# A change to a kernel

A Trainium2 kernel in Tile for eight cores. Each change is traced through the code before it is run; then its result is given, and at the end why.

## The reference

~~~python
import numpy as np
import jax
import jax.numpy as jnp
def _softmax(x, axis=-1):
    return jax.nn.softmax(x, axis=axis)
def _gelu(x):
    return jax.nn.gelu(x, approximate=True)
def _silu(x):
    return jax.nn.silu(x)
def _sigmoid(x):
    return jax.nn.sigmoid(x)
def _layernorm(x, axis=-1, eps=1e-05):
    m = jnp.mean(x, axis=axis, keepdims=True)
    v = jnp.var(x, axis=axis, keepdims=True)
    return (x - m) / jnp.sqrt(v + eps)
def _scatter_add(tgt, idx, src, axis=0):
    return tgt.at[idx].add(src)
def _segment_sum(src, seg, n):
    return jax.ops.segment_sum(src, seg, n)
kernel_name = 'mk_adj_preln_d2_adj_r2_287347'
def setup_float32(seed: int=0):
    np.random.seed(seed)
    _w = jnp.asarray
    def _rec_inputs():
        import jax
        import jax.numpy as jnp
        _gk = jax.random.key(0)
        x = -0.0005207 + 1.001 * jax.random.normal(jax.random.fold_in(_gk, 1), (4096, 128), jnp.float32)
        _w = (1.0 + jnp.arange(4096, dtype=jnp.float32)) ** (-0.5)
        _w = _w / _w.mean()
        _pij = jnp.clip(0.000488281 * _w[:, None] * _w[None, :], 0.0, 1.0)
        _a = jax.random.uniform(jax.random.fold_in(_gk, 2), (4096, 4096)) < _pij
        _af = _a.astype(jnp.float32)
        adj = _af
        return (x, adj)
    x, adj = _rec_inputs()
    def _L0_gnn_setup():
        import jax, jax.numpy as jnp
        import numpy as np
        NEG_INF = -9000000000000000.0
        NEG_SLOPE = 0.2
        key = jax.random.key(0)
        k1, k2, k3, k4 = jax.random.split(key, 4)
        N, d_in, d_out = (4096, 128, 128)
        x = jax.random.normal(k1, (N, d_in), dtype=jnp.float32)
        adj = jax.random.randint(k2, (N, N), 0, 2).astype(jnp.float32)
        W = jax.random.normal(k3, (d_in, d_out), dtype=jnp.float32) * (1.0 / np.sqrt(d_in))
        a = jax.random.normal(k4, (2 * d_out,), dtype=jnp.float32) * (1.0 / np.sqrt(2 * d_out))
        return {'x': x, 'adj': adj, 'W': W, 'a': a}
    _L0_gnn_all = _L0_gnn_setup()
    _L0_gnn_in = {k: v for k, v in _L0_gnn_all.items() if k in ('W', 'a')}
    del _L0_gnn_all
    def _L1_gnn_setup():
        import jax, jax.numpy as jnp
        import numpy as np
        N = 4096
        D = 128
        CUTOFF = 1.0
        MU = 1.0
        SIGMA = 0.5
        def sensitivity(r, mu, sigma):
            return jnp.exp(-(1.0 / r - 1.0 / mu) ** 2 / (2.0 * sigma * sigma))
        key = jax.random.key(0)
        k_z, k_d, k_w = jax.random.split(key, 3)
        z = jax.random.normal(k_z, (N, D), dtype=jnp.float32)
        dist_matrix = jax.random.uniform(k_d, (N, N), dtype=jnp.float32) * 2.0 + 0.05
        W = jax.random.normal(k_w, (D, D), dtype=jnp.float32)
        B = jnp.zeros((D,), dtype=jnp.float32)
        return {'z': z, 'dist_matrix': dist_matrix, 'W': W, 'B': B}
    _L1_gnn_all = _L1_gnn_setup()
    _L1_gnn_in = {k: v for k, v in _L1_gnn_all.items() if k in ('W', 'B')}
    del _L1_gnn_all
    return {'x': x, 'adj': adj, 'L0_gnn_W': _L0_gnn_in['W'], 'L0_gnn_a': _L0_gnn_in['a'], 'L1_gnn_W': _L1_gnn_in['W'], 'L1_gnn_B': _L1_gnn_in['B']}
def reference_float32(x, adj, L0_gnn_W, L0_gnn_a, L1_gnn_W, L1_gnn_B):
    import jax
    import jax.numpy as jnp
    def _L0_gnn_ref(x, adj, W, a):
        import jax, jax.numpy as jnp
        import numpy as np
        NEG_INF = -9000000000000000.0
        NEG_SLOPE = 0.2
        d_out = W.shape[1]
        Wh = x @ W
        e_src = Wh @ a[:d_out]
        e_dst = Wh @ a[d_out:]
        e = jax.nn.leaky_relu(e_src[:, None] + e_dst[None, :], NEG_SLOPE)
        N = Wh.shape[0]
        mask = (adj > 0) | jnp.eye(N, dtype=bool)
        e = jnp.where(mask, e, NEG_INF)
        alpha = jax.nn.softmax(e, axis=1)
        h = alpha @ Wh
        return h
    def _L1_gnn_ref(z, dist_matrix, W, B):
        import jax, jax.numpy as jnp
        import numpy as np
        N = 4096
        D = 128
        CUTOFF = 1.0
        MU = 1.0
        SIGMA = 0.5
        def sensitivity(r, mu, sigma):
            return jnp.exp(-(1.0 / r - 1.0 / mu) ** 2 / (2.0 * sigma * sigma))
        msg = z @ W + B
        sens = sensitivity(dist_matrix, MU, SIGMA)
        weights = jnp.where(dist_matrix < CUTOFF, sens, 0.0)
        return weights @ msg
    h = jnp.maximum(_layernorm(x, axis=-1), 0.0)
    x = x + _L0_gnn_ref(h, adj, L0_gnn_W, L0_gnn_a)
    h = jnp.maximum(_layernorm(x, axis=-1), 0.0)
    x = x + _L1_gnn_ref(h, adj, L1_gnn_W, L1_gnn_B)
    return x
_drawn_inputs = setup_float32
def setup_float32(seed=0):
    import zlib
    import numpy as np
    out = dict(_drawn_inputs(seed))
    spreads = {'L1_gnn_B': (0.0, 0.1)}
    factors = {}
    for name, (base, spread) in spreads.items():
        noise = np.random.default_rng([zlib.crc32(name.encode()), seed]).standard_normal(out[name].shape)
        drawn = base * np.exp(spread * noise) if base else spread * noise
        out[name] = jnp.asarray(drawn.astype(out[name].dtype))
    for name, factor in factors.items():
        out[name] = (out[name] * factor).astype(out[name].dtype)
    return out
def setup_inputs():
    return {k: jnp.asarray(v).astype(jnp.bfloat16) for k, v in setup_float32(0).items()}
def reference(**inputs):
    out = reference_float32(**{k: v.astype(jnp.float32) for k, v in inputs.items()})
    return jax.tree.map(lambda v: v.astype(jnp.bfloat16), out)
~~~

## The kernel

This version passes the check below.

~~~python
import math
from concourse import bass, mybir
from concourse.libnrt import PhysicalAddress, get_dma_mask_from_physical, logical_to_physical_core_id
BF = mybir.dt.bfloat16
F32 = mybir.dt.float32
F16 = mybir.dt.float16
I16 = mybir.dt.int16
I32 = mybir.dt.int32
ALU = mybir.AluOpType
ACT = mybir.ActivationFunctionType
ENG = mybir.EngineType
RG = [list(range(8))]
CORES = ("core_a", "core_b", "hbm")
EPS = 1e-5
NEG10 = -14080
PAY = 130
BOUND = 30.0
F_MAX = math.exp(40.0)
GUARD = (ENG.DVE, ENG.PE, ENG.Pool)
HEAT, WARM = 9, 4
NEWT_CLAMP, NEWT_C, NEWT_S = -14976, 8.53125, 0.05505395
DERF = math.sqrt(math.pi) / 2
LN_EXP_SET = 6
def input_shard_spec():
    return {"x": (CORES, None), "adj": (CORES, None)}
def after(tc, ins, dep):
    tc.add_manual_dep(
        ins.ins, dep.ins.name,
        mybir.DependencyInfo(mybir.DependencyClass.Sync, mybir.DependencyReason.DATA), reason="dma order",
    )
def kernel(tc, ins, outs):
    nc = tc.nc
    x, adj, W0, a0, W1, B1 = (ins[k] for k in ("x", "adj", "L0_gnn_W", "L0_gnn_a", "L1_gnn_W", "L1_gnn_B"))
    out = outs[0]
    pid = nc.sync.partition_id()
    with (
        tc.sbuf_pool(name="const", bufs=1) as cp,
        tc.sbuf_pool(name="big", bufs=1) as bp,
        tc.sbuf_pool(name="work", bufs=3) as gp,
        tc.sbuf_pool(name="guard", bufs=1) as fp,
        tc.psum_pool(name="tr", bufs=1) as trp,
        tc.psum_pool(name="acc", bufs=1) as accp,
        tc.manual_schedule(engines={ENG.DVE, ENG.Activation, ENG.PE, ENG.SP, ENG.Pool}),
    ):
        x_sb = cp.tile([128, 4, 128], BF, name="x_sb")
        nc.sync.dma_start(out=x_sb[:], in_=x[:, :].rearrange("(p b) d -> p b d", b=4))
        w0_sb = cp.tile([128, 128], BF, name="w0_sb")
        nc.scalar.dma_start(out=w0_sb[:], in_=W0[:, :])
        a_bc = cp.tile([128, 256], BF, name="a_bc")
        nc.sync.dma_start(out=a_bc[:], in_=a0[:].unsqueeze(0).to_broadcast([128, 256]))
        nc.scalar.add_instruction(
            mybir.InstLoadActFuncSet(
                name=nc.get_next_instruction_name(), act_func_set_id=LN_EXP_SET, engine=ENG.Activation, ins=[], outs=[]
            )
        )
        adj_sb = bp.tile([128, 8, 4, 512], BF, name="adj_sb")
        adj_v = adj[:, :].rearrange("(p b) (c j) -> c p b j", b=4, c=8)
        for c in range(3):
            nc.sync.dma_start(out=adj_sb[:, c], in_=adj_v[c])
        ident = cp.tile([128, 128], BF, name="ident")
        nc.gpsimd.memset(ident[:], 0.0)
        nc.gpsimd.affine_select(
            out=ident[:], in_=ident[:], compare_op=ALU.not_equal, fill=1.0, base=0,
            pattern=[[-1, 128]], channel_multiplier=1,
        )
        mhalf = cp.tile([128, 4], F32, name="mhalf")
        nc.vector.memset(mhalf[:], -0.5)
        ones = cp.tile([128, 128], BF, name="ones")
        nc.vector.memset(ones[:], 1.0)
        ones4 = cp.tile([128, 512], BF, name="ones4")
        nc.vector.memset(ones4[:], 1.0)
        junk_ps = accp.tile([128, 512], F32, name="acc1")
        for k in range(HEAT):
            nc.tensor.matmul(
                junk_ps[:], lhsT=ones[:], rhs=ones4[:], start=(k == 0), stop=(k == HEAT - 1)
            )
        yT = bp.tile([128, 32, 512], F16, name="yT")
        wT = yT[:].bitcast(BF)
        tn = ("trA", "trC", "trB")
        rt = {}
        def tiles(c, halves=(0, 1)):
            if c not in rt:
                rt[c] = trp.tile([128, 4, 4, 128], BF, name=tn[c % 3])
            for h in halves:
                for u in (2 * h, 2 * h + 1):
                    for ib in range(4):
                        blk = adj_sb[:, c, ib].rearrange("p (q e) -> p e q", e=4)[:, u]
                        nc.tensor.transpose(rt[c][:, u, ib], blk, ident[:])
        def ln(c, us=slice(0, 4)):
            nc.scalar.activation(
                out=yT[:, 4 * c + us.start:4 * c + us.stop].rearrange("p u i -> p (u i)"),
                in_=rt[c][:, us].rearrange("p u b i -> p (u b i)"), func=ACT.Ln, bias=1e-18,
            )
        def clip(c):
            ysl = yT[:, 4 * c:4 * c + 4]
            nc.vector.tensor_scalar(
                out=ysl.bitcast(I16), in0=ysl.bitcast(I16), scalar1=NEG10, scalar2=None, op0=ALU.min
            )
        def exp(c):
            ysl = yT[:, 4 * c:4 * c + 4]
            nc.scalar.activation(out=ysl, in_=ysl, func=ACT.Exp, scale=-1.0)
        def derf(c):
            nc.scalar.activation(
                out=wT[:, 4 * c:4 * c + 4], in_=yT[:, 4 * c:4 * c + 4],
                func=ACT.Derivative_Erf, scale=math.sqrt(2.0), bias=-math.sqrt(2.0),
            )
        ident16 = cp.tile([128, 128], F16, name="ident16")
        nc.gpsimd.tensor_copy(ident16[:], ident[:])
        nu, ne = {}, {}
        def newt_a(c):
            nu[c] = cp.tile([128, 4, 512], BF, name=f"nu{c}")
            ne[c] = cp.tile([128, 4, 512], F16, name=f"ne{c}")
            nc.vector.tensor_scalar(
                out=nu[c][:].bitcast(I16), in0=adj_sb[:, c].bitcast(I16), scalar1=-1.0, scalar2=float(NEWT_CLAMP),
                op0=ALU.mult, op1=ALU.min,
            )
            for h in range(2):
                hs = slice(2 * h, 2 * h + 2)
                nc.gpsimd.tensor_tensor(out=ne[c][:, hs], in0=adj_sb[:, c, hs], in1=nu[c][:, hs], op=ALU.mult)
        def newt_b(c):
            for h in range(2):
                e = ne[c][:, 2 * h:2 * h + 2]
                nc.gpsimd.tensor_scalar(out=e, in0=e, scalar1=1.0, scalar2=NEWT_C, op0=ALU.mult, op1=ALU.add)
                nc.gpsimd.tensor_tensor(out=e, in0=e, in1=nu[c][:, 2 * h:2 * h + 2], op=ALU.mult)
        def newt_s(c):
            for h in range(2):
                e = ne[c][:, 2 * h:2 * h + 2]
                nc.gpsimd.tensor_scalar(out=e, in0=e, scalar1=NEWT_S, scalar2=1.0, op0=ALU.mult, op1=ALU.add)
        def newt_c(c):
            v = ne[c][:].bitcast(I16)
            nc.vector.tensor_scalar(out=v, in0=v, scalar1=NEG10, scalar2=None, op0=ALU.min)
        def newt_t(c, tag):
            pt = trp.tile([128, 4, 4, 128], F16, name=tag)
            for u in range(4):
                for ib in range(4):
                    blk = ne[c][:, ib].rearrange("p (q e) -> p e q", e=4)[:, u]
                    nc.tensor.transpose(pt[:, u, ib], blk, ident16[:])
            return pt
        def newt_w(c, pt, parts=1):
            n = 4 // parts
            for k in range(0, 4, n):
                nc.scalar.activation(
                    out=wT[:, 4 * c:4 * c + 4, k * 128:(k + n) * 128],
                    in_=pt[:, :, k:k + n].rearrange("p u b i -> p u (b i)"),
                    func=ACT.Derivative_Erf, scale=math.sqrt(2.0),
                )
        st0 = cp.tile([128, 4, 6], F32, name="st0")
        mv0 = cp.tile([128, 4, 2], F32, name="mv0")
        rs0 = cp.tile([128, 4], F32, name="rs0")
        for b in range(4):
            nc.vector.bn_stats(st0[:, b], x_sb[:, b])
        for b in range(4):
            nc.vector.bn_aggr(mv0[:, b], st0[:, b])
        nc.scalar.activation(out=rs0[:], in_=mv0[:, :, 1], func=ACT.Ln, bias=EPS)
        nc.scalar.activation(out=rs0[:], in_=rs0[:], func=ACT.Exp, scale=-0.5)
        wa = cp.tile([128, 2], F32, name="wa")
        junk = cp.tile([128, 2, 128], F32, name="junk")
        for k in range(2):
            nc.vector.scalar_tensor_tensor(
                out=junk[:, k], in0=w0_sb[:], scalar=1.0, in1=a_bc[:, k * 128:(k + 1) * 128],
                op0=ALU.mult, op1=ALU.mult, accum_out=wa[:, k:k + 1],
            )
        wab = cp.tile([128, 2], BF, name="wab")
        nc.vector.tensor_copy(wab[:], wa[:])
        hn0 = cp.tile([128, 4, 128], BF, name="hn0")
        for b in range(4):
            nc.vector.tensor_scalar(
                out=hn0[:, b], in0=x_sb[:, b], scalar1=mv0[:, b, 0:1], scalar2=rs0[:, b:b + 1],
                op0=ALU.subtract, op1=ALU.mult,
            )
        wsrc = cp.tile([128, 128], BF, name="wsrc")
        nc.vector.tensor_scalar(out=wsrc[:], in0=ones[:], scalar1=wa[:, 0:1], scalar2=None, op0=ALU.mult)
        pt_sd = accp.tile([128, 512], F32, name="acc0")
        pt0 = pt_sd[:, 0:256].bitcast(BF).rearrange("p (b i) -> p b i", b=4)
        sd = pt_sd[:, 256:264].rearrange("p (b k) -> p b k", b=4)
        for b in range(4):
            nc.tensor.transpose(pt0[:, b], hn0[:, b], ident[:])
        hT = cp.tile([128, 4, 128], BF, name="hT")
        nc.vector.tensor_scalar(out=hT[:], in0=pt0, scalar1=0.0, scalar2=None, op0=ALU.max)
        for b in range(4):
            nc.tensor.matmul(sd[:, b], lhsT=hT[:, b], rhs=wab[:], start=(b == 0), stop=(b == 3))
        wh = accp.tile([128, 4, 128], F32, name="acc1")
        s_ps = trp.tile([128, 512], F32, name="trB")
        for b in range(4):
            nc.tensor.matmul(wh[:, b], lhsT=hT[:, b], rhs=w0_sb[:], start=(b == 0), stop=(b == 3))
        nc.tensor.matmul(s_ps[:], lhsT=wsrc[:], rhs=hT[:].rearrange("p b i -> p (b i)"), start=True, stop=True)
        tiles(0)
        F_exp = cp.tile([128, 4], F32, name="F_exp")
        F_own = cp.tile([128, 4], F32, name="F_own")
        d_own = cp.tile([128, 4], F32, name="d_own")
        D_bc = cp.tile([128, 512], BF, name="D_bc")
        mine = cp.tile([128, 4, PAY], BF, name="mine")
        nc.gpsimd.memset(mine[:, :, 129:130], 0.0)
        qd = cp.tile([128, 4, 2], F32, name="qd")
        nc.scalar.activation(out=qd[:, :, 0], in_=sd[:, :, 1], func=ACT.Exp, scale=0.8, bias=-0.8 * BOUND)
        nc.scalar.activation(out=qd[:, :, 1], in_=sd[:, :, 1], func=ACT.Copy)
        nc.scalar.activation(out=F_exp[:], in_=sd[:, :, 1], func=ACT.Exp, scale=0.2)
        for dst in (F_own[:], mine[:, :, 128]):
            nc.vector.tensor_scalar(
                out=dst, in0=F_exp[:], scalar1=1.0 / F_MAX, scalar2=F_MAX, op0=ALU.max, op1=ALU.min
            )
        sent = nc.vector.tensor_tensor(
            out=mine[:, :, 0:128], in0=wh[:], in1=F_own[:].unsqueeze(2).to_broadcast([128, 4, 128]), op=ALU.mult
        )
        every = cp.tile([128, 8, 4, PAY], BF, name="every")
        eqd = cp.tile([128, 8, 4, 2], F32, name="eqd")
        ev_f = every[:].rearrange("p r b f -> p r (b f)")
        eqd_f = eqd[:].rearrange("p r b f -> p r (b f)")
        with tc.collective(replica_groups=RG, shared_outs=[eqd_f, ev_f], sems=2) as cc:
            inc0 = cc.remote_dma_broadcast_einops(
                eqd_f, qd[:].rearrange("p b f -> p (b f)"), remote_sem=cc.sems[0], repeat="R p f -> S p R f"
            )
            inc1 = cc.remote_dma_broadcast_einops(
                ev_f, mine[:].rearrange("p b f -> p (b f)"), remote_sem=cc.sems[1], repeat="R p f -> S p R f"
            )
            cc.wait_inc(cc.sems[0], inc0, acquire=[eqd_f])
            cc.wait_inc(cc.sems[1], inc1, acquire=[ev_f])
        nc.scalar.activation(out=D_bc[:], in_=s_ps[:], func=ACT.Exp, scale=-0.8, bias=-0.8 * BOUND)
        nc.scalar.activation(out=d_own[:], in_=sd[:, :, 0], func=ACT.Exp, scale=-0.8, bias=-0.8 * BOUND)
        def hold(dma):
            after(tc, dma, sent)
        hold(nc.sync.dma_start(out=adj_sb[:, 3], in_=adj_v[3]))
        dgl = cp.tile([128, 4], BF, name="dgl")
        with nc.allow_non_contiguous_dma(reason="diagonal"):
            nc.sync.dma_start(
                out=dgl[:].unsqueeze(2),
                in_=bass.AP(tensor=adj.tensor if hasattr(adj, "tensor") else adj, offset=pid * 512,
                            ap=[[4 * 4096 + 4, 128], [4097, 4], [1, 1]]),
            )
        for c in range(4, 8):
            nc.sync.dma_start(out=adj_sb[:, c], in_=adj_v[c])
        w1_sb = cp.tile([128, 128], BF, name="w1_sb")
        nc.sync.dma_start(out=w1_sb[:], in_=W1[:, :])
        b_bc = cp.tile([128, 128], BF, name="b_bc")
        nc.sync.dma_start(out=b_bc[:], in_=B1[:].unsqueeze(0).to_broadcast([128, 128]))
        h2 = cp.tile([128, 4, PAY], BF, name="h2")
        nc.gpsimd.memset(h2[:, :, 128:130], 1.0)
        gq = cp.tile([128, 4], F32, name="gq")
        cd = cp.tile([128, 4], F32, name="cd")
        cdiag = cp.tile([128, 4, 128], BF, name="cdiag")
        acc = []
        gts = {}
        s_own = cp.tile([128, 4], F32, name="s_own")
        nc.scalar.activation(out=s_own[:], in_=sd[:, :, 0], func=ACT.Copy)
        ones36 = cp.tile([128, 36], F32, name="ones36")
        nc.gpsimd.memset(ones36[:], 1.0)
        cnt = cp.tile([128, 1], F32, name="cnt")
        over = cp.tile([128, 36], F32, name="over")
        flag = cp.tile([1, 1], I32, name="flag")
        def guard():
            for src, o in ((eqd[:, :, :, 1].rearrange("p r b -> p (r b)"), slice(0, 32)), (s_own[:], slice(32, 36))):
                nc.vector.tensor_tensor(out=over[:, o], in0=src, in1=src, op=ALU.mult)
            nc.vector.scalar_tensor_tensor(
                out=over[:], in0=over[:], scalar=BOUND * BOUND, in1=ones36[:], op0=ALU.is_gt, op1=ALU.mult, accum_out=cnt[:]
            )
            total = pt_sd[0:1, 300:301]
            nc.tensor.matmul(total, lhsT=cnt[:], rhs=ones36[:, 0:1], start=True, stop=True)
            clip(0)
            nc.vector.tensor_copy(flag[:], total)
            acc.extend(accp.tile([128, 2, 129], F32, name=f"acc{g}") for g in range(2))
        def vec(t, between=None):
            gts[t] = gp.tile([128, 4, 512], BF, name="gt")
            for u in range(4):
                nc.vector.tensor_scalar(
                    out=gts[t][:, u], in0=D_bc[:], scalar1=eqd[:, t, u, 0:1], scalar2=None, op0=ALU.max
                )
            if between is not None:
                between()
            for h in range(2):
                hs = slice(2 * h, 2 * h + 2)
                g2 = gts[t][:, hs].rearrange("p u i -> p (u i)")
                nc.vector.tensor_tensor(
                    out=g2, in0=g2, in1=rt[t][:, hs].rearrange("p u b i -> p (u b i)").bitcast(I16), op=ALU.min
                )
        def amm(t, blocks=range(4), us=range(4)):
            for u in us:
                for b in blocks:
                    nc.tensor.matmul(
                        acc[b // 2][:, b % 2], lhsT=gts[t][:, u, b * 128:(b + 1) * 128], rhs=every[:, t, u, 0:129],
                        start=(t == 0 and u == 0 and b % 2 == 0), stop=(t == 7 and u == 3 and b % 2 == 1),
                    )
        ln(0)
        newt_a(1)
        tiles(2)
        tiles(1)
        ln(2)
        nc.vector.tensor_tensor(out=gq[:], in0=qd[:, :, 0], in1=d_own[:], op=ALU.max)
        vec(0, guard)
        exp(0)
        amm(0)
        rv = nc.values_load(
            flag[0:1, 0:1], engines=GUARD, min_val=0, max_val=128 * 36,
            skip_runtime_bounds_check_because="a count of at most 36 in each of 128 partitions",
        )
        newt_b(1)
        newt_s(1)
        vec(1, lambda: clip(2))
        exp(2)
        tiles(3)
        ln(3)
        amm(1)
        tiles(4)
        ln(4)
        vec(2)
        amm(2)
        nc.vector.scalar_tensor_tensor(out=cd[:], in0=dgl[:], scalar=0.0, in1=gq[:], op0=ALU.is_le, op1=ALU.mult)
        vec(3, lambda: clip(3))
        exp(3)
        for b in range(4):
            nc.gpsimd.tensor_scalar(out=cdiag[:, b], in0=ident[:], scalar1=cd[:, b:b + 1], scalar2=None, op0=ALU.mult)
        tiles(5)
        newt_a(5)
        newt_b(5)
        amm(3)
        tiles(6)
        ln(6)
        vec(4, lambda: clip(4))
        exp(4)
        amm(4)
        tiles(7)
        ln(7)
        vec(5, lambda: clip(6))
        exp(6)
        amm(5)
        vec(6, lambda: clip(7))
        exp(7)
        for b in range(4):
            nc.tensor.matmul(acc[b // 2][:, b % 2], lhsT=cdiag[:, b], rhs=mine[:, b, 0:129], start=False, stop=False)
        amm(6)
        vec(7)
        amm(7, us=(0, 1))
        for g in range(2):
            amm(7, (2 * g, 2 * g + 1), (2, 3))
        newt_c(1)
        with tc.If(rv > 0, preferred_fallthrough_block=False):
            base = fp.tile([128, 1], F32, name="base")
            nc.gpsimd.memset(base[:], math.e)
            rest = fp.tile([128, 32], F32, name="rest")
            nc.vector.tensor_copy(rest[:], eqd[:, :, :, 1].rearrange("p r b -> p (r b)"))
            part = fp.tile([128, 3, 32], BF, name="part")
            for k in range(3):
                nc.vector.tensor_copy(part[:, k], rest[:])
                nc.vector.tensor_tensor(out=rest[:], in0=rest[:], in1=part[:, k], op=ALU.subtract)
            d_all = fp.tile([128, 8, 512], F32, name="d_all")
            for c in range(8):
                pd = trp.tile([128, 4, 128], F32, name="trC")
                for u in range(4):
                    for k in range(3):
                        nc.tensor.matmul(
                            pd[:, u], lhsT=part[:, k, 4 * c + u:4 * c + u + 1].to_broadcast([128, 128]), rhs=ident[:],
                            start=(u == 0 and k == 0), stop=(u == 3 and k == 2),
                        )
                nc.vector.tensor_copy(d_all[:, c].rearrange("p (q e) -> p e q", e=4), pd[:])
            finv = fp.tile([128, 32], F32, name="finv")
            nc.vector.reciprocal(finv[:], every[:, :, :, 128].rearrange("p r b -> p (r b)"))
            es = fp.tile([128, 4], F32, name="es")
            nc.vector.tensor_tensor(out=es[:], in0=s_own[:], in1=qd[:, :, 1], op=ALU.add)
            nc.vector.scalar_tensor_tensor(out=es[:], in0=es[:], scalar=0.2, in1=es[:], op0=ALU.mult, op1=ALU.max)
            top = fp.tile([128, 4], F32, name="top")
            for b in range(4):
                sb = s_own[:, b:b + 1]
                tb = top[:, b:b + 1]
                pen = fp.tile([128, 8, 512], BF, name="pen")
                nc.vector.tensor_scalar(
                    out=pen[:], in0=adj_sb[:, :, b], scalar1=0.0, scalar2=-1e38, op0=ALU.is_le, op1=ALU.mult
                )
                e = fp.tile([128, 8, 512], F32, name="e")
                nc.vector.tensor_scalar(out=e[:], in0=d_all[:], scalar1=sb, scalar2=None, op0=ALU.add)
                nc.vector.scalar_tensor_tensor(out=e[:], in0=e[:], scalar=0.2, in1=e[:], op0=ALU.mult, op1=ALU.max)
                nc.vector.tensor_tensor(out=e[:], in0=e[:], in1=pen[:], op=ALU.min)
                nc.vector.tensor_reduce(out=tb, in_=e[:].rearrange("p c j -> p (c j)"), axis=mybir.AxisListType.X, op=ALU.max)
                nc.vector.tensor_tensor(out=tb, in0=tb, in1=es[:, b:b + 1], op=ALU.max)
                nc.vector.tensor_scalar(out=e[:], in0=e[:], scalar1=tb, scalar2=None, op0=ALU.subtract)
                p = fp.tile([128, 8, 512], BF, name="p")
                nc.gpsimd.tensor_tensor(
                    out=p[:].rearrange("p c j -> p (c j)"), in0=base[:].to_broadcast([128, 4096]),
                    in1=e[:].rearrange("p c j -> p (c j)"), op=ALU.pow,
                )
                for h in range(2):
                    pt = trp.tile([128, 16, 128], BF, name="trC")
                    lt = fp.tile([128, 16, 128], BF, name="lt")
                    for k in range(16):
                        t, u = divmod(16 * h + k, 4)
                        nc.tensor.transpose(pt[:, k], p[:, t].rearrange("p (q e) -> p e q", e=4)[:, u], ident[:])
                    for k in range(16):
                        n = 16 * h + k
                        nc.vector.tensor_scalar(
                            out=lt[:, k], in0=pt[:, k], scalar1=finv[:, n:n + 1], scalar2=None, op0=ALU.mult
                        )
                    for k in range(16):
                        t, u = divmod(16 * h + k, 4)
                        nc.tensor.matmul(
                            acc[b // 2][:, b % 2], lhsT=lt[:, k], rhs=every[:, t, u, 0:129],
                            start=(b % 2 == 0 and h == 0 and k == 0), stop=False,
                        )
            nc.vector.tensor_tensor(out=es[:], in0=es[:], in1=top[:], op=ALU.subtract)
            nc.gpsimd.tensor_tensor(out=es[:], in0=base[:].to_broadcast([128, 4]), in1=es[:], op=ALU.pow)
            nc.vector.scalar_tensor_tensor(out=es[:], in0=dgl[:], scalar=0.0, in1=es[:], op0=ALU.is_le, op1=ALU.mult)
            fown = fp.tile([128, 4], F32, name="fown")
            nc.vector.reciprocal(fown[:], mine[:, :, 128])
            nc.vector.tensor_tensor(out=es[:], in0=es[:], in1=fown[:], op=ALU.mult)
            for b in range(4):
                ld = fp.tile([128, 128], BF, name="ld")
                nc.vector.tensor_scalar(out=ld[:], in0=ident[:], scalar1=es[:, b:b + 1], scalar2=None, op0=ALU.mult)
                nc.tensor.matmul(
                    acc[b // 2][:, b % 2], lhsT=ld[:], rhs=mine[:, b, 0:129], start=False, stop=(b % 2 == 1)
                )
        npt = {1: newt_t(1, "trA")}
        for c in (0, 2, 3, 4, 6, 7):
            derf(c)
        newt_w(1, npt[1])
        warm = trp.tile([128, 512], F32, name="trB")
        for k in range(WARM):
            nc.tensor.matmul(
                warm[:], lhsT=ident[:], rhs=D_bc[:], start=(k == 0), stop=(k == WARM - 1)
            )
        x1 = cp.tile([128, 4, 128], F32, name="x1")
        rinv = cp.tile([128, 4], F32, name="rinv")
        r1 = cp.tile([128, 4, 128], F32, name="r1")
        st1 = cp.tile([128, 4, 6], F32, name="st1")
        mv1 = cp.tile([128, 4, 2], F32, name="mv1")
        ve1 = cp.tile([128, 4], F32, name="ve1")
        rs1 = cp.tile([128, 4], F32, name="rs1")
        h2s = [cp.tile([128, 8, 2, PAY], BF, name=f"h2s{g}") for g in range(2)]
        h2f = [t[:].rearrange("p r b f -> p r (b f)") for t in h2s]
        GS = [slice(0, 2), slice(2, 4)]
        with tc.collective(replica_groups=RG, shared_outs=h2f, sems=2) as cc:
            incs = []
            def resid(g):
                nc.vector.reciprocal(rinv[:, GS[g]], acc[g][:, :, 128])
                for b in (2 * g, 2 * g + 1):
                    nc.vector.scalar_tensor_tensor(
                        out=x1[:, b], in0=acc[g][:, b % 2, 0:128], scalar=rinv[:, b:b + 1], in1=x_sb[:, b],
                        op0=ALU.mult, op1=ALU.add,
                    )
            def norm(g):
                for b in (2 * g, 2 * g + 1):
                    nc.vector.bn_stats(st1[:, b], x1[:, b])
                for b in (2 * g, 2 * g + 1):
                    nc.vector.bn_aggr(mv1[:, b], st1[:, b])
                nc.vector.tensor_scalar(out=ve1[:, GS[g]], in0=mv1[:, GS[g], 1], scalar1=EPS, scalar2=None, op0=ALU.add)
                nc.gpsimd.tensor_tensor(out=rs1[:, GS[g]], in0=ve1[:, GS[g]], in1=mhalf[:, GS[g]], op=ALU.pow)
                for b in (2 * g, 2 * g + 1):
                    nc.vector.tensor_scalar(
                        out=r1[:, b], in0=x1[:, b], scalar1=mv1[:, b, 0:1], scalar2=0.0, op0=ALU.subtract, op1=ALU.max
                    )
            def send(g):
                for b in (2 * g, 2 * g + 1):
                    nc.vector.tensor_scalar(
                        out=h2[:, b, 0:128], in0=r1[:, b], scalar1=rs1[:, b:b + 1], scalar2=None, op0=ALU.mult
                    )
                incs.append(cc.remote_dma_broadcast_einops(
                    h2f[g], h2[:, GS[g]].rearrange("p b f -> p (b f)"), remote_sem=cc.sems[g], repeat="R p f -> S p R f"
                ))
            resid(0)
            norm(0)
            resid(1)
            send(0)
            norm(1)
            send(1)
            for g in range(2):
                cc.wait_inc(cc.sems[g], incs[g], acquire=[h2f[g]])
        newt_s(5)
        newt_c(5)
        bsc = cp.tile([128, 128], F32, name="bsc")
        nc.vector.tensor_scalar(out=bsc[:], in0=b_bc[:], scalar1=DERF, scalar2=None, op0=ALU.mult)
        acc2 = [accp.tile([128, 2, 129], F32, name=f"acc{g}") for g in range(2)]
        def l1mm(gi, gj, chunks):
            for c in chunks:
                for q in range(2):
                    for b in (2 * gi, 2 * gi + 1):
                        nc.tensor.matmul(
                            acc2[gi][:, b % 2], lhsT=wT[:, 4 * c + 2 * gj + q, b * 128:(b + 1) * 128],
                            rhs=h2s[gj][:, c, q, 0:129],
                            start=c == 0 and gj == 0 and q == 0 and b % 2 == 0,
                            stop=c == 5 and gj == 1 and q == 1 and b % 2 == 1,
                        )
        for gj in range(2):
            for gi in range(2):
                l1mm(gi, gj, (0, 2, 3, 4))
        npt[5] = newt_t(5, "trC")
        newt_w(5, npt[5], 2)
        for gi, chunks in ((0, (6, 7, 1)), (1, (6, 7)), (0, (5,))):
            for c in chunks:
                for gj in range(2):
                    l1mm(gi, gj, (c,))
        zn = cp.tile([128, 4, 128], BF, name="zn")
        zT = cp.tile([128, 4, 128], BF, name="zT")
        xr = cp.tile([128, 4, 128], F32, name="xr")
        x2 = cp.tile([128, 4, 128], BF, name="x2")
        res = [adj_sb[:, g, :, :].rearrange("p b j -> p (b j)").rearrange("p (r f) -> p r f", r=8) for g in range(2)]
        out_v = out[:, :].rearrange("(r p g b) d -> g p r (b d)", r=8, g=2, b=2)
        rsum = cp.tile([128, 4], F32, name="rsum")
        ptz = trp.tile([128, 2, 8, 128], BF, name="trC")
        def tail(g, between=None):
            nc.scalar.activation(out=zn[:, GS[g]], in_=acc2[g][:, :, 0:128], func=ACT.Copy, scale=DERF)
            nc.scalar.activation(out=rsum[:, GS[g]], in_=acc2[g][:, :, 128], func=ACT.Copy)
            if between:
                between[0]()
            for q in range(2):
                nc.tensor.transpose(ptz[:, g, q], zn[:, 2 * g + q], ident[:])
            nc.scalar.activation(out=zT[:, GS[g]], in_=ptz[:, g, 0:2], func=ACT.Copy)
            for b in (2 * g, 2 * g + 1):
                nc.vector.scalar_tensor_tensor(
                    out=xr[:, b], in0=bsc[:], scalar=rsum[:, b:b + 1], in1=x1[:, b], op0=ALU.mult, op1=ALU.add,
                )
            if between:
                between[1]()
            o = trp.tile([128, 2, 128], F32, name=("trB", "trA")[g])
            for q in range(2):
                nc.tensor.matmul(o[:, q], lhsT=zT[:, 2 * g + q], rhs=w1_sb[:], start=(q == 0), stop=(q == 1))
            nc.vector.tensor_tensor(out=x2[:, GS[g]], in0=o[:], in1=xr[:, GS[g]], op=ALU.add)
        tail(0, [lambda gj=gj: l1mm(1, gj, (1,)) for gj in range(2)])
        for gj in range(2):
            l1mm(1, gj, (5,))
        tail(1)
        with tc.collective(replica_groups=RG, shared_outs=res, sems=2) as cc:
            for arm in tc.SwitchCoreId([ENG.Pool]):
                rank = arm.logical % 8
                root = logical_to_physical_core_id(arm.logical - rank, arm.node_id_4)
                to = PhysicalAddress.from_phys(root)
                if rank:
                    for g in range(2):
                        cc.remote_dma(
                            res[g][:, rank], x2[:, GS[g]].rearrange("p b f -> p (b f)"), remote_sem=cc.sems[g],
                            pid=to.pnc, routing_id=to.rid,
                            dma_engine_mask=get_dma_mask_from_physical(int(arm) % 128, root),
                        )
                else:
                    cc.wait_entry_barrier(synchronizes=[])
                    inc = 0
                    for r in range(1, 8):
                        frm = logical_to_physical_core_id(arm.logical + r, arm.node_id_4)
                        inc += bin(get_dma_mask_from_physical(frm, root)).count("1")
                    for g in range(2):
                        cc.wait_inc(cc.sems[g], inc, acquire=[res[g][:, 1:8]])
        for g in range(2):
            nc.scalar.dma_start(out=out_v[g, :, 0], in_=x2[:, GS[g]].rearrange("p b f -> p (b f)"))
            nc.sync.dma_start(out=out_v[g, :, 1:8], in_=res[g][:, 1:8])
~~~

## The check

Each version is built for the chip and then run in the instruction-level simulator with its race detector on. The run must end, and the outputs must be finite and agree with the reference within bounds. A version can fail by a data race, a semaphore race, a deadlock, NaN or inf, wrong values, a read of memory that it has not written, or a refusal by the build. The simulator fills memory that was never written with NaN and refuses most reads of bytes that still belong to an earlier tile. Tile gives a tile its slot at its first write; tiles of one tag take their slots in the order in which the code first writes them, while other ready work may be reordered; a deadlock over slots is found when the kernel is built.

## Change 1, to the kernel above

~~~diff
--- before.py
+++ after.py
@@ -251,7 +251,7 @@
             for src, o in ((eqd[:, :, :, 1].rearrange("p r b -> p (r b)"), slice(0, 32)), (s_own[:], slice(32, 36))):
                 nc.vector.tensor_tensor(out=over[:, o], in0=src, in1=src, op=ALU.mult)
             nc.vector.scalar_tensor_tensor(
-                out=over[:], in0=over[:], scalar=BOUND * BOUND, in1=ones36[:], op0=ALU.is_gt, op1=ALU.mult, accum_out=cnt[:]
+                out=over[:], in0=over[:], scalar=0.0, in1=ones36[:], op0=ALU.is_gt, op1=ALU.mult, accum_out=cnt[:]
             )
             total = pt_sd[0:1, 300:301]
             nc.tensor.matmul(total, lhsT=cnt[:], rhs=ones36[:, 0:1], start=True, stop=True)
~~~

### Trace

1. The diff has one hunk, inside `guard()`. The scalar of the `is_gt` comparison goes from `BOUND * BOUND` (900) to 0.0. It touches the values in `over`, `cnt`, `total` and `flag`, and so the register `rv`. No tile, bank, semaphore, tag or shape changes.

2. What does `flag` become? `over` holds squares: columns 0..31 from `eqd[..., 1]`, columns 32..35 from `s_own`. These are dot products of real data, so practically every square is above 0. Each `is_gt` gives 1, times `ones36`, and `accum_out=cnt[:]` is about 36 per partition. The matmul with a ones column sums 128 partitions: 128*36 = 4608. That equals the declared `max_val=128 * 36`, so the bound holds. fp32 holds 4608 exactly, and `tensor_copy` to I32 yields 4608.

3. Who takes the branch? `with tc.If(rv > 0, ...)` was skipped while no square exceeded 900. Now every core enters it, and the values that its body leaves in `acc` go to `resid`. The body must therefore be correct itself.

4. Do its PSUM tiles conflict? `pd` is 4*128*4 = 2048 bytes, one bank, under `trC`; `pt` is 16*128*2 = 4096 bytes, two banks. The previous `trC` tile is `rt[7]` (7 % 3 = 1), last read by `vec(7)`, which precedes the If. Tile orders the reuse. No fault here.

5. Does accumulation into `acc` restart properly? For b=0, h=0, k=0 `start` is true. The Trainium skill's PSUM page says the first flagged matmul clears the bits of the whole bank over the written quadrants. So b=0 overwrites columns 0..128, and b=1, with no `start`, meets clear bits at columns 129..257 and overwrites as well. b=2 and b=3 repeat this in the second bank. The later `ld` matmuls add the diagonal. The old sums vanish as intended.

6. Is the layout of `d_all` right? For c=0, u=0, lhsT is a column of `part` broadcast to 128 columns against `ident`, so every output row m holds d[n]. Three bf16 parts restore fp32. The copy into `"p (q e) -> p e q"` puts u at e, so j = 4q+u; c=7, u=3 uses column 31. That agrees with the adjacency order.

7. Do the factors cancel? `finv` is 1/F from `every[..., 128]`, and `lt` times `every[..., 0:129]` gives p*Wh and p. `fown` does the same for `mine`. This is consistent.

8. Is the mask right? `pen` is `(adj <= 0) * -1e38`: non-edge gives -1e38, edge gives 0 (as -0). Scores are leaky: max(0.2e, e). Then `nc.vector.tensor_tensor(out=e[:], in0=e[:], in1=pen[:], op=ALU.min)`. For a non-edge min(e, -1e38) = -1e38, as needed. For an edge with e = -0.1 the result is -0.1. For an edge with e = 0.8 the result is min(0.8, 0) = 0. So positive edge scores are flattened to 0.

9. Does a later line restore the lost score? `tb` is the maximum over the clipped e, then over `es`. `e - tb` and `pow` follow; nothing rereads `d_all` for that block. `es`, the self term, never meets `pen` and stays unclipped at, say, 0.8. The self weight is then exp(0.8) = 2.2 times that of an edge which should have equal weight. The normaliser in column 128 uses the same wrong weights.

10. How large is this? Entries of W have scale 1/sqrt(128) and of `a` 1/sqrt(256), so scores are some tenths to above 1, of both signs. Rows have about two neighbours on average. Weights shift by factors of 1.3 to 2, and Wh has elements near 0.7, so many outputs move by about 0.1 on values near 1. In the reference the second layer is zero (adjacency 0 gives exp(-inf), 1 is not below the cutoff), so the output is x plus this attention and nothing dilutes the error.

11. NaN? pow(e, -1e38) underflows to 0, and the self term or edges keep the sum positive. F is clamped above 0. All finite.

12. Ranking: build, order and bounds show no fault. The clipped positive scores arise on every schedule, in each row with a positive edge. The forecast is finite but wrong values; the remaining doubt is the width of the check's bounds.

Verdict before the run: it gives wrong values (chance of passing: 17 in 100).

### Result

The version gave wrong values.

~~~text
AssertionError: relative error 1.472719e-01 > 2e-2
assert 0.14727185138044832 < 0.02
~~~

## Trying a fix

Step 8 found it. The relative error 1.472719e-01, against the allowed 2e-2, comes from `op=ALU.min` with a `pen` that is zero on edges. The penalty is built as an addend, so adding it keeps each edge score and still sends every non-edge to about -1e38.

~~~diff
--- before.py
+++ after.py
@@ -368,5 +368,5 @@
                 nc.vector.tensor_scalar(out=e[:], in0=d_all[:], scalar1=sb, scalar2=None, op0=ALU.add)
                 nc.vector.scalar_tensor_tensor(out=e[:], in0=e[:], scalar=0.2, in1=e[:], op0=ALU.mult, op1=ALU.max)
-                nc.vector.tensor_tensor(out=e[:], in0=e[:], in1=pen[:], op=ALU.min)
+                nc.vector.tensor_tensor(out=e[:], in0=e[:], in1=pen[:], op=ALU.add)
                 nc.vector.tensor_reduce(out=tb, in_=e[:].rearrange("p c j -> p (c j)"), axis=mybir.AxisListType.X, op=ALU.max)
                 nc.vector.tensor_tensor(out=tb, in0=tb, in1=es[:, b:b + 1], op=ALU.max)
~~~

An edge score plus -0 is unchanged, and a non-edge score plus -1e38 stays finite in fp32 and gives a power of 0. Operands, shapes and order are unchanged, so no new race or space demand arises. What remains is a second value fault in the body that clipping hid, or bf16 rounding of `p` and `lt`; each rounding is well under one percent against the 2e-2 bound. Chance of passing: 91 in 100.

The patched version passed the check.

The run confirms that `op=ALU.add` brings the values within the bound; the patched version was not run on a chip. It cures the fault: edge scores pass unchanged and non-edges still vanish. It gives up neither an overlap nor any part of the change, since `scalar=0.0` stands and the branch is still taken. The single hunk was tested alone. The code shows no other place with this slip.

## Why change 1 failed

The rule comes from the code: a penalty of 0 for kept entries is neutral under addition, but under a minimum it is a ceiling of 0. Before the change `scalar=BOUND * BOUND` kept the block from running on these inputs, so the original kernel's same `min` line did no harm. A chip would compute the same wrong weights, as this is plain arithmetic and not a checker rule.

The trace in hindsight. The forecast was right, by the true cause. Steps 8 and 9 decided it, and they hold. The result settles the doubt of step 12 over the width of the bounds. The patched version, which still takes the branch, also bears out steps 4 to 7 in the simulator. Recounts agree: 128*36 = 4608, 2048 bytes for `pd`, 4096 for `pt`, exp(0.8) = 2.2. The size in step 10 was an estimate, as was the count of nonzero squares in step 2.

To carry over. When a change to a threshold makes a formerly skipped branch run, check that branch's arithmetic as new code; for a mask whose kept value is 0, test `min` against positive scores as well as negative ones.
